# A change to a kernel

A Trainium2 kernel in raw Bass for eight cores. Each change is traced through the code before it is run; then its result is given, and at the end why.

## The inputs

The reference program's inputs, by name, type and shape, before any split over the cores:

~~~text
x: float32 [8, 64, 256, 4]
x_txt: int32 [8, 77]
L0_tok_Wq_w: float32 [64, 64]
L0_tok_Wq_b: float32 [64]
L0_tok_Wk_w: float32 [64, 64]
L0_tok_Wk_b: float32 [64]
L0_tok_Wv_w: float32 [64, 64]
L0_tok_Wv_b: float32 [64]
L0_tok_w_bias: float32 [256, 256]
L0_tok_out_w: float32 [256, 256]
L0_tok_out_b: float32 [256]
L0_tok_ln_g: float32 [256]
L0_tok_ln_b: float32 [256]
L0_tok_local_mask: bool [256, 256]
L0_txt_emb_table: float32 [50257, 64]
L0_txt_conv_w: float32 [3, 64, 64]
L0_txt_conv_b: float32 [64]
L0_txt_spos0: float32 [64, 64]
L0_txt_spos1: float32 [64, 64]
L0_attn_q_proj_weight: float32 [256, 256]
L0_attn_k_proj_weight: float32 [256, 256]
L0_attn_v_proj_weight: float32 [256, 256]
L0_attn_o_proj_weight: float32 [256, 256]
L0_ffn_w_gate: int32 [768, 256]
L0_ffn_w_up: int32 [768, 256]
L0_ffn_w_down: int32 [256, 768]
~~~

## The kernel

This version passes the check below. Parts that the changes do not touch are left out, as marked.

~~~python
from contextlib import ExitStack
import numpy as np
import concourse.bass as bass
from concourse import mybir
CORES = 8
F, L, H4 = 64, 256, 4
MODEL = H4 * F
T = 77
S = L + T
HEADS, HD = 16, 16
HIDDEN = 768
P = 128
CH = MODEL // P
HC = HIDDEN // P
TILES = [(0, P), (P, P), (2 * P, T)]
QT = S // 3
QTE = QT + QT % 2
QW = [S, S - P, T]
QOFF = [0, S, 2 * S - P]
PW = sum(QW)
SB = -(-S // 32)
EPS = 1e-5
MASKED = -1e30
HSCALE = 0.5
WARM, WARM_NORM, WARM_FFN = (3, 3, 2), (6, 2), 7
HPAIRS = HEADS // 2
STK = 64
GROUPS = HEADS // 4
BIG = 256.0
BY_TENSOR = (0, 1)
FIRST = {1: [("W", 0, 0), ("W", 0, 1), ("W", 1, 0), ("W", 1, 1)]}
BETWEEN = {3: [("W", 2, 0)], 5: [("V", 0, 1), ("V", 0, 2)], 7: [("V", 1, 1), ("T", 6, 0), ("V", 1, 2)]}
AFTER = {3: [("W", 2, 1)], 4: [("V", 0, 0)], 6: [("V", 1, 0)]}
def _step(i):
    units = [("T", i - 2, 0)] if i >= 2 else []
    units += [("M", i, 1)] + FIRST.get(i, []) + [("X", i - 1, 0)]
    if i >= 2:
        units += [("T", i - 2, 1)]
    units += BETWEEN.get(i, [])
    if i + 1 < HPAIRS:
        units += [("M", i + 1, 0)]
    return units + AFTER.get(i, [])
UNITS = [("P", 1, 0), ("Q", 0, 0), ("K", 0, 0), ("Q", 1, 0), ("K", 1, 0), ("M", 0, 0), ("M", 0, 1), ("M", 1, 0),
         ("P", 1, 1), ("P", 1, 2)]
# ... lines 45 to 48 left out
def place(unit):
    kind, pr, f = unit
    if kind == "P":
        return (0, 3)[pr]
    if kind == "M":
        return 1 if f else (0, 2)[pr % 2]
    return (0, 2)[f] if pr >= HPAIRS - 2 else (2, 0)[(pr + f) % 2]
def read_out(unit):
    kind, pr, f = unit
    return {"P": ("low_ready", 2 * pr + 2), "M": ("row_max", 2 * pr + f + 1),
            "T": ("exp_done", 3 * pr + 2 * f + 1)}[kind]
FFN_ORDER = (2, 0, 1)
def build(nc, x_mix, x_flat, tokens, pos, wkvq, wbt, maskt, outw, rows3,
          emb, convw, spos, wqkv_t, wo_t, select, fourth, shift_rows, wgu, wd, out):
    f32, bf16, f16 = mybir.dt.float32, mybir.dt.bfloat16, mybir.dt.float16
    i32, u8 = mybir.dt.int32, mybir.dt.uint8
    ALU, ACT, AX = mybir.AluOpType, mybir.ActivationFunctionType, mybir.AxisListType
    ctx = ExitStack()
    with ctx:
        def sb(name, shape, dt=f32):
            return ctx.enter_context(nc.sbuf_tensor(name, shape, dt))
# ... lines 70 to 77 left out
        tok_sb = sb("tok_sb", [T, 1], i32)
        pos_sb = sb("pos_sb", [T, F])
        emb_sb = sb("emb_sb", [T, F])
        conv_sb = sb("conv_sb", [F + 1, 3, F])
        spos_sb = sb("spos_sb", [P, F])
        xcT = sb("xcT", [F + 1, T + 2])
# ... lines 84 to 87 left out
        selT = sb("selT", [P, T])
        xs = sb("xs", [P, 2, 2, P])
        xf = sb("xf", [P, 2, MODEL])
        xfb = sb("xfb", [P, 2, MODEL])
        wkvq_sb = sb("wkvq_sb", [P, 5 * F + 1])
        pick = sb("pick", [P, P], bf16)
        bias_parts = sb("bias_parts", [P, 2 * F], bf16)
# ... lines 95 to 97 left out
        mask_sb = sb("mask_sb", [P, 2, L], u8)
        wbm = sb("wbm", [P, 2, L])
        ew = sb("ew", [P, 2, L])
        outw_sb = sb("outw_sb", [P, CH, MODEL])
        rows_sb = sb("rows_sb", [P, 3, MODEL])
# ... lines 103 to 111 left out
        st_f, mv_f, ve_f, rs_f = sb("st_f", [P, 3, 6]), sb("mv_f", [P, 3, 2]), sb("ve_f", [P, 3]), sb("rs_f", [P, 3])
        wqkv_sb = sb("wqkv_sb", [P, 3, CH, MODEL])
        wo_sb = sb("wo_sb", [P, 2, MODEL])
        sel_sb = sb("sel_sb", [P, 4, 4, P], f16)
        shift_sb = sb("shift_sb", [P, 1])
        xln = sb("xln", [P, 3, MODEL])
        xlnT = sb("xlnT", [P, CH, S])
        q_hi, q_lo, k_hi, k_lo = (sb(n, [P, CH, S], f16) for n in ("q_hi", "q_lo", "k_hi", "k_lo"))
        QS = sb("QS", [P, HPAIRS, S + S % 2], f16)
        KS = sb("KS", [P, HPAIRS, S + S % 2], f16)
        V = sb("V", [P, 3, HEADS, 2 * HD])
# ... lines 123 to 137 left out
        hTl = sb("hTl", [P, HC, S], f16)
        ost = sb("ost", [P, 3, MODEL])
        wgu_sb = sb("wgu_sb", [P, 2, CH, HIDDEN], f16)
        wd_sb = sb("wd_sb", [P, HC, MODEL], f16)
        turned_rows = nc.dram_tensor("stack_rows", (2, 2, P, 4, S), f16).ap()
        ones = nc.const_aps.tensor(1.0, [P, 512], bf16)
        PAIRS = [ctx.enter_context(nc.psum_tensor(f"banks{i}", [P, 1024], f32)) for i in range(4)]
        bank = [PAIRS[i // 2][:, 512 * (i % 2):512 * (i % 2) + 512] for i in range(8)]
        VALUES = (bank[0][:, 0:MODEL], bank[1][:, 0:MODEL], bank[7][:, 0:MODEL])
        RES = (bank[2][:, 0:MODEL], bank[2][:, MODEL:2 * MODEL], bank[6][:, 0:MODEL])
        def stack_bank(u):
            return (bank[2:4], bank[4:6])[u[1]]["QK".index(u[0])]
        WV = (bank[7], bank[7], bank[3], bank[0])
        MAXIMA = bank[6][:, 0:3 * QTE // 2].bitcast(f16)
        XFT = (bank[7], bank[4], bank[3])
        DEN = ((bank[5], bank[6]), (bank[0], bank[1]))
        NUM = (bank[7], bank[2])
        ROWS = (slice(0, F), slice(F, P))
        def by_head(a):
            return a.rearrange("p (q r d) -> p r q d", q=2, r=2)
        def keys_values(t, kv):
            return PAIRS[t].rearrange("p (r z q w d) -> p r z q w d", r=2, z=2, q=2, w=2)[:, :, 0, :, kv, :]
        LAST = (slice(0, P), slice(P, S))
        STACK_ROWS = (slice(P // 2, P), slice(0, P))
        MIX_AT, ATT_AT = (0, 2), (1, 3, 4)
        STEPS = ((0, 1), (1, 3), (3, 5))
        LAST_BLOCKS = ((2 * P // 32, SB), (0, 2 * P // 32))
        GATE_UP = (bank[0:2], bank[4:6])
        DOWN = (bank[2], bank[3], bank[6])
        XT = bank[3:6]
        names = """loaded_tok loaded_x loaded_x_rest loaded_wkvq loaded_wb loaded_mask xfb_ready loaded_text loaded_xf loaded_rows
        loaded_outw loaded_qkv loaded_sel loaded_shift loaded_wo loaded_ffw consts_ready mask_consts zeros_ready gathered
        dve_consts picked bias_split half_bias mix_consts ew_ready
        kv_mm q_mm ek_ready ekv_ready tq_ready sg_ready den_mm num_mm den_inverse gate_by_den y_ready mixout_mm
        mix_bn mix_aggr mix_gain eps_ready rstd_ready resid_ready text_step text_shifted text_tr text_mm text_act
        att_bn att_aggr att_applied
        xt_tr xt_copied xt_copied_last qk_mm high_ready low_ready stack_mm first_queries stacked
        v_mm v_ready row_max_mm row_max maxima_ready
        mt_tr shifted st_mm exp_done selected pv_mm sums_turned sums_inverted weighed joined oproj_mm resid_kept
        ffn_bn ffn_aggr ffn_eps ffn_rstd ffn_applied fxt_tr
        fx_hi fx_lo gate_mm up_mm tanh_done a_ready h_ready h_hi h_lo h_last h_hi_last h_lo_last
        down_mm final_ready out_stored""".split()
        names += ["fourth_rows", "rows_out_0", "rows_out_1", "stacks_2", "stacks_4", "stacks_6"]
        s = {n: ctx.enter_context(nc.semaphore(n)) for n in names}
        block = ctx.enter_context(nc.Block())
        @block.sync
        def _(sp):
            def load(dst, src, name):
                sp.dma_start(dst, src).then_inc(s[name], 16)
            load(xs[:, 0, :, :], x_mix[:, 0, :, :], "loaded_x")
            load(xs[:, 1, :, :], x_mix[:, 1, :, :], "loaded_x_rest")
            load(mask_sb[:, :, :], maskt, "loaded_mask")
            load(pos_sb[:, :], pos, "loaded_text")
            load(conv_sb[:, :, :], convw, "loaded_text")
            load(rows_sb[:, :, :], rows3, "loaded_rows")
            load(xf[:, :, :], x_flat, "loaded_xf")
            load(outw_sb[:, :, :], outw, "loaded_outw")
            load(spos_sb[:, :], spos, "loaded_text")
            load(shift_sb[:, :], shift_rows, "loaded_shift")
            for c in range(2):
                rows = STACK_ROWS[c]
                for qk in range(2):
                    load(turned_rows[c, qk, rows, 3, :], fourth[qk, rows, :], "fourth_rows")
            sp.wait_ge(s["gathered"], 16)
            load(wqkv_sb[:, :, :, :], wqkv_t, "loaded_qkv")
            load(sel_sb[:, :, :, :], select, "loaded_sel")
            load(wo_sb[:, :, :], wo_t, "loaded_wo")
            def rows_out(c):
                rows = STACK_ROWS[c]
                count = rows.stop - rows.start
                for halved, parts in (("high_ready", ((q_hi, slice(0, 2), 2), (k_hi, slice(0, 4, 2), 2))),
                                      ("low_ready", ((q_lo, slice(2, 3), 1), (k_lo, slice(1, 2), 1)))):
                    for qk, (src, slots, n) in enumerate(parts):
                        sp.wait_ge(s[halved], 2 * c + qk + 1)
                        sp.dma_start(turned_rows[c, qk, rows, slots, :],
                                     src[rows, c, :].unsqueeze(1).to_broadcast([count, n, S])) \
                            .then_inc(s[f"rows_out_{c}"], 16)
            def stacks_in(c, pr):
                sp.wait_ge(s["fourth_rows"], 64)
                sp.wait_ge(s[f"rows_out_{c}"], 64)
                row = 2 * HD * (pr % 4)
                for qk, stack in enumerate((QS, KS)):
                    sp.dma_start(stack[:, pr:pr + 2, 0:S],
                                 turned_rows[c, qk, row:row + 4 * HD, :, :].rearrange("(r i) s w -> (i s) r w", r=2)) \
                        .then_inc(s[f"stacks_{pr}"], 16)
            rows_out(0)
            stacks_in(0, 2)
            rows_out(1)
            stacks_in(1, 4)
            stacks_in(1, 6)
            sp.wait_ge(s["final_ready"], 2)
            sp.dma_start(out[0:2 * P, :].rearrange("(t p) m -> p t m", t=2), ost[:, 0:2, :]) \
                .then_inc(s["out_stored"], 16)
            sp.wait_ge(s["final_ready"], 3)
            sp.dma_start(out[2 * P:S, :], ost[0:T, 2, :]).then_inc(s["out_stored"], 16)
            sp.wait_ge(s["out_stored"], 32)
        @block.gpsimd
        def _(pool):
            g = nc.gpsimd
            g.memset(ident[:, :], 0.0).then_inc(s["consts_ready"], 1)
            g.memset(ident_h[:, :], 0.0).then_inc(s["consts_ready"], 1)
            pool.wait_ge(s["consts_ready"], 2)
            for m in (ident, ident_h):
                g.affine_select(out=m[:, :], in_=m[:, :], compare_op=ALU.not_equal, fill=1.0, base=0,
                                pattern=[[-1, P]], channel_multiplier=1).then_inc(s["consts_ready"], 1)
            g.memset(nhalf[:, :], -0.5)
            g.memset(half[:, :], 0.5).then_inc(s["consts_ready"], 1)
            g.memset(eye[:, :, :], 0.0).then_inc(s["mask_consts"], 1)
            g.memset(causal[:, :, :], 0.0).then_inc(s["mask_consts"], 1)
            pool.wait_ge(s["mask_consts"], 2)
            for r in ROWS:
                g.affine_select(out=eye[r, :, :], in_=eye[r, :, :], compare_op=ALU.not_equal, fill=1.0, base=0,
                                pattern=[[F, 2], [-1, QT]], channel_multiplier=1).then_inc(s["mask_consts"], 1)
                g.affine_select(out=causal[r, :, :], in_=causal[r, :, :], compare_op=ALU.is_ge, fill=MASKED, base=0,
                                pattern=[[F, 2], [-1, QT]], channel_multiplier=1).then_inc(s["mask_consts"], 1)
            pool.wait_ge(s["mask_consts"], 6)
            pool.wait_ge(s["loaded_tok"], 16)
            g.indirect_dma_start(emb_sb[:, :], None, emb, bass.IndirectOffsetOnAxis(tok_sb[:, 0:1], 0)) \
                .then_inc(s["gathered"], 16)
            g.memset(V[:, :, :, :], 0.0).then_inc(s["zeros_ready"], 1)
            pool.wait_ge(s["zeros_ready"], 1)
# ... lines 259 to 261 left out
            def biased_input(t):
                pool.wait_ge(s["loaded_xf"], 16)
                pool.wait_ge(s["loaded_rows"], 16)
                g.tensor_tensor(xfb[:, t, :], xf[:, t, :], rows_sb[:, 0, :], ALU.add).then_inc(s["xfb_ready"], 1)
            def gate(t, c):
                pool.wait_ge(s["den_inverse"], CH * t + c + 1)
                r = slice(P * t, P * t + P)
                g.tensor_tensor(gd[:, c, r], rden[:, c, r], sg[:, c, r], ALU.mult).then_inc(s["gate_by_den"], 1)
            def inverse_roots(n):
                pool.wait_ge(s["eps_ready"], n + 1)
                a, b = STEPS[n]
                g.tensor_tensor(rs_x[:, a:b], ve_x[:, a:b], nhalf[:, 0:b - a], ALU.pow).then_inc(s["rstd_ready"], 1)
            def ffn_inverse_root(t, count):
                rows = TILES[t][1]
                pool.wait_ge(s["ffn_eps"], count)
                g.tensor_tensor(rs_f[0:rows, t:t + 1], ve_f[0:rows, t:t + 1], nhalf[0:rows, 0:1], ALU.pow) \
                    .then_inc(s["ffn_rstd"], 1)
# ... lines 279 to 285 left out
            inverse_roots(0)
            pool.wait_ge(s["text_step"], 2)
            g.tensor_tensor(selx[:, :, :], resid[0:T, 2, :].rearrange("p (k w f) -> p k w f", k=2, w=2)[:, :, 0, :],
                            smx[:, :].unsqueeze(2).to_broadcast([T, 2, F]), ALU.subtract).then_inc(s["text_shifted"], 1)
            pool.dma_start(wgu_sb[:, :, :, :], wgu).then_inc(s["loaded_ffw"], 16)
            inverse_roots(1)
            pool.dma_start(wd_sb[:, :, :], wd).then_inc(s["loaded_ffw"], 16)
            inverse_roots(2)
            def split_max(pr):
                pool.wait_ge(s["row_max"], 2 * pr + 2)
                if pr >= 2:
                    pool.wait_ge(s["mt_tr"], pr - 1)
                m = mx[0:QT, pr, :, :]
                hi, lo = (mhl[0:QT, pr % 2, :, :].rearrange("p t (e w) -> p t e w", e=2)[:, :, :, 3 + 4 * n]
                          for n in range(2))
                g.tensor_scalar(hi, m, -1.0 / BIG, None, ALU.mult).then_inc(s["maxima_ready"], 1)
                pool.wait_ge(s["maxima_ready"], 3 * pr + 1)
                g.tensor_scalar(mbig[0:QT, :, :], hi, BIG, None, ALU.mult).then_inc(s["maxima_ready"], 1)
                pool.wait_ge(s["maxima_ready"], 3 * pr + 2)
                g.tensor_tensor(lo, m, mbig[0:QT, :, :], ALU.add).then_inc(s["maxima_ready"], 1)
            for u in UNITS:
                kind, pr, f = u
                if kind == "M" and f == 1:
                    split_max(pr)
                if kind != "T":
                    continue
                for kt in ((0,), (1, 2))[f]:
                    rows = TILES[kt][1]
                    pool.wait_ge(s["exp_done"], 3 * pr + kt + 1)
                    blk = probs[0:rows, pr, :, QOFF[kt]:QOFF[kt] + rows]
                    g.affine_select(out=blk, in_=blk, compare_op=ALU.is_ge, fill=0.0, base=0,
                                    pattern=[[0, 2], [1, rows]], channel_multiplier=-1).then_inc(s["selected"], 1)
            for n, t in enumerate(FFN_ORDER):
                ffn_inverse_root(t, n + 1)
            for c in range(HC - 1):
                pool.wait_ge(s["h_hi"], c + 1)
                g.tensor_tensor(hTl[:, c, :], hh[:, c % 2, :], hTh[:, c, :], ALU.subtract).then_inc(s["h_lo"], 1)
        @block.scalar
        def _(act):
            a = nc.scalar
            act.dma_start(tok_sb[:, :], tokens).then_inc(s["loaded_tok"], 16)
            act.dma_start(wkvq_sb[:, :], wkvq).then_inc(s["loaded_wkvq"], 16)
            act.dma_start(wb_sb[:, :, :], wbt).then_inc(s["loaded_wb"], 16)
            a.activation(wake[0:1, :], ones[0:1, 0:1], ACT.Exp).then_inc(s["ew_ready"], 1)
            act.wait_ge(s["loaded_wkvq"], 16)
            a.copy(bias_parts[:, :], wkvq_sb[:, 3 * F:5 * F]).then_inc(s["bias_split"], 1)
            a.activation(half_bq[:, :], wkvq_sb[:, 5 * F:5 * F + 1], ACT.Copy, scale=0.5).then_inc(s["half_bias"], 1)
            for t in range(2):
                act.wait_ge(s["kv_mm"], t + 1)
                a.activation(by_head(ekv[:, t, 1, :]), keys_values(t, 0), ACT.Exp) \
                    .then_inc(s["ek_ready"], 1)
            act.wait_ge(s["mix_consts"], 1)
            a.activation(ew[:, :, :], wbm[:, :, :], ACT.Exp).then_inc(s["ew_ready"], 1)
            act.wait_ge(s["q_mm"], 1)
            act.wait_ge(s["half_bias"], 1)
            a.activation(tq[:, :, :], bank[4].rearrange("p (c l) -> p c l", c=CH), ACT.Tanh,
                         bias=half_bq[:, 0:1], scale=0.5) \
                .then_inc(s["tq_ready"], 1)
            act.wait_ge(s["consts_ready"], 5)
            act.wait_ge(s["tq_ready"], 1)
            a.activation(sg[:, :, :], tq[:, :, :], ACT.Identity, bias=half[:, 0:1], scale=0.5) \
                .then_inc(s["sg_ready"], 1)
            act.wait_ge(s["loaded_shift"], 16)
            act.wait_ge(s["text_tr"], 1)
            act.wait_ge(s["dve_consts"], 2)
            a.copy(xcT[0:F, 2:T + 2], bank[5][0:F, 0:T]).then_inc(s["text_act"], 1)
            text = resid[0:T, 2, :].rearrange("p (k w f) -> p k w f", k=2, w=2)
            act.wait_ge(s["text_mm"], 1)
            a.copy(text[:, 1, 0, :], bank[6][0:T, 0:F]).then_inc(s["text_act"], 1)
            act.wait_ge(s["text_shifted"], 1)
            a.activation(selx[:, :, :], selx[:, :, :], ACT.Exp).then_inc(s["text_act"], 1)
            act.wait_ge(s["text_tr"], 2)
            a.copy(selT[:, :], bank[5][:, P:P + T]).then_inc(s["text_act"], 1)
            act.wait_ge(s["text_step"], 4)
            act.wait_ge(s["text_mm"], 2)
            for k, src in enumerate((bank[6][0:T, F:2 * F], bank[5][0:T, L:L + F])):
                a.activation(text[:, k, 1, :], src, ACT.Copy, scale=srec[:, k:k + 1]).then_inc(s["text_act"], 1)
            for n in range(2):
                t0, rows = TILES[n]
                act.wait_ge(s["xt_tr"], n + 1)
                a.copy(xlnT[:, :, t0:t0 + rows], XT[n][:, 0:CH * P].rearrange("p (c w) -> p c w", c=CH)[:, :, 0:rows]) \
                    .then_inc(s["xt_copied"], 1)
            def high_halves(pr):
                for qk, dst in enumerate((q_hi, k_hi)):
                    act.wait_ge(s["qk_mm"], 2 * pr + qk + 1)
                    a.copy(dst[:, pr, :], PAIRS[(0, 3)[pr]][:, 512 * qk:512 * qk + S]).then_inc(s["high_ready"], 1)
            def query_stack(pr, src):
                act.wait_ge(s["stack_mm"], 2 * BY_TENSOR.index(pr) + 1)
                a.copy(QS[:, pr, 0:S], src[:, 0:S]).then_inc(s["stacked"], 1)
            def key_stack(pr, src):
                act.wait_ge(s["stack_mm"], 2 * BY_TENSOR.index(pr) + 2)
                a.activation(KS[:, pr, 0:S], src[:, 0:S], ACT.Identity, bias=shift_sb[:, 0:1]).then_inc(s["stacked"], 1)
            def value_copies(t):
                act.wait_ge(s["v_mm"], t + 1)
                rows = TILES[t][1]
                for b in range(2):
                    last = a.copy(V[0:rows, t, :, :].rearrange("p (c b j) w -> p c b j w", b=2, j=4)
                                  [:, :, b, :, HD * b:HD * b + HD],
                                  VALUES[t][0:rows, :].rearrange("p (c b j d) -> p c b j d", b=2, j=4, d=HD)[:, :, b])
                last.then_inc(s["v_ready"], 1)
            high_halves(0)
            act.wait_ge(s["zeros_ready"], 3)
            for u in UNITS:
                kind, pr, f = u
                if kind == "Q" and pr:
# ... lines 391 to 397 left out
                elif kind == "T":
                    pair = PAIRS[place(u)]
                    act.wait_ge(s["st_mm"], 2 * pr + f + 1)
                    for kt in ((0,), (1, 2))[f]:
                        rows, off = TILES[kt][1], (0, 0, QW[1])[kt]
                        a.activation(probs[0:rows, pr, :, QOFF[kt]:QOFF[kt] + QW[kt]],
                                     pair[0:rows, :].rearrange("p (e w) -> p e w", e=2)[:, :, off:off + QW[kt]],
                                     ACT.Exp, scale=HD ** -0.5).then_inc(s["exp_done"], 1)
            for n, t in enumerate(FFN_ORDER):
                t0, rows = TILES[t]
# ... lines 408 to 427 left out
        def _(dve):
# ... lines 429 to 436 left out
            v.memset(mhl[:, :, :, :], 0.0).then_inc(s["dve_consts"], 1)
            bias = wkvq_sb[:, 3 * F:5 * F]
            dve.wait_ge(s["loaded_wkvq"], 16)
            dve.wait_ge(s["bias_split"], 1)
# ... lines 441 to 446 left out
            v.tensor_tensor(bias_parts[F + 32:P, :], bias_rest[F + 32:P, :], bias_parts[F + 32:P, :], ALU.subtract) \
                .then_inc(s["bias_split"], 1)
            dve.wait_ge(s["loaded_wb"], 16)
            dve.wait_ge(s["loaded_mask"], 16)
            v.tensor_tensor(wbm[:, :, :], wb_sb[:, :, :], mask_sb[:, :, :], ALU.mult).then_inc(s["mix_consts"], 1)
            for t in range(2):
                dve.wait_ge(s["ek_ready"], t + 1)
                v.tensor_tensor(by_head(ekv[:, t, 0, :]), by_head(ekv[:, t, 1, :]), keys_values(t, 1), ALU.mult).then_inc(s["ekv_ready"], 1)
            xe_x1 = resid[0:T, 2, :].rearrange("p (k w f) -> p k w f", k=2, w=2)
            def average(t, c):
                r = slice(P * t, P * t + P)
                dve.wait_ge(s["num_mm"], t + 1)
                dve.wait_ge(s["gate_by_den"], CH * t + c + 1)
                v.tensor_tensor(yT[:, c, r], gd[:, c, r], NUM[t][:, P * c:P * c + P], ALU.mult).then_inc(s["y_ready"], 1)
            def invert(t, c):
                dve.wait_ge(s["den_mm"], CH * t + c + 1)
                v.reciprocal(rden[:, c, P * t:P * t + P], DEN[t][c][:, 0:P]) \
                    .then_inc(s["den_inverse"], 1)
            class Norm:
                def __init__(self, name, st, mv, ve, rs):
                    self.name, self.st, self.mv, self.ve, self.rs = name, st, mv, ve, rs
                def sums(self, t, src):
                    rows = TILES[t][1]
                    v.bn_stats(self.st[0:rows, t, :], src).then_inc(s[self.name + "_bn"], 1)
                def moments(self, t, count):
                    rows = TILES[t][1]
                    dve.wait_ge(s[self.name + "_bn"], count)
                    v.bn_aggr(self.mv[0:rows, t, :], self.st[0:rows, t, :]).then_inc(s[self.name + "_aggr"], 1)
                def add_eps(self, t, tiles):
                    rows = TILES[t][1]
                    dve.wait_ge(s[self.name + "_aggr"], tiles)
                    v.tensor_scalar(self.ve[0:rows, t:t + 1], self.mv[0:rows, t, 1:2], EPS, None, ALU.add) \
                        .then_inc(s[self.name + "_eps"], 1)
                def apply(self, t, count, src, dst):
                    rows = TILES[t][1]
                    dve.wait_ge(s[self.name + "_rstd"], count)
                    v.tensor_scalar(dst[0:rows, t, :], src, self.mv[0:rows, t, 0:1], self.rs[0:rows, t:t + 1],
                                    ALU.subtract, ALU.mult).then_inc(s[self.name + "_applied"], 1)
            def mix_sums(t):
                dve.wait_ge(s["mixout_mm"], t + 1)
                v.bn_stats(st_m[:, t, :], bank[3 + t][:, 0:MODEL]).then_inc(s["mix_bn"], 1)
            def mix_moments(t):
                dve.wait_ge(s["mix_bn"], t + 1)
                v.bn_aggr(mv_x[:, MIX_AT[t], :], st_m[:, t, :]).then_inc(s["mix_aggr"], 1)
            def gain(t):
                dve.wait_ge(s["mix_aggr"], t + 1)
                v.scalar_tensor_tensor(out=hg[:, t, :], in0=bank[3 + t][:, 0:MODEL], scalar=mv_x[:, MIX_AT[t], 0:1],
                                       in1=rows_sb[:, 1, :], op0=ALU.subtract, op1=ALU.mult).then_inc(s["mix_gain"], 1)
            def shift(t):
                dve.wait_ge(s["rstd_ready"], t + 1)
                dve.wait_ge(s["mix_gain"], t + 1)
                v.scalar_tensor_tensor(out=resid[:, t, :], in0=hg[:, t, :], scalar=rs_x[:, MIX_AT[t]:MIX_AT[t] + 1],
                                       in1=rows_sb[:, 2, :], op0=ALU.mult, op1=ALU.add).then_inc(s["resid_ready"], 1)
            def att_sums(t):
                rows = TILES[t][1]
                if t < 2:
                    dve.wait_ge(s["resid_ready"], t + 1)
                else:
                    dve.wait_ge(s["text_act"], 6)
                v.bn_stats(st_a[0:rows, t, :], resid[0:rows, t, :]).then_inc(s["att_bn"], 1)
            def att_moments(t):
                rows = TILES[t][1]
                dve.wait_ge(s["att_bn"], t + 1)
                v.bn_aggr(mv_x[0:rows, ATT_AT[t], :], st_a[0:rows, t, :]).then_inc(s["att_aggr"], 1)
            def add_eps(n, mix_count, att_count):
                dve.wait_ge(s["mix_aggr"], mix_count)
                if att_count:
                    dve.wait_ge(s["att_aggr"], att_count)
                a, b = STEPS[n]
                v.tensor_scalar(ve_x[:, a:b], mv_x[:, a:b, 1], EPS, None, ALU.add).then_inc(s["eps_ready"], 1)
            def att_apply(t):
                rows, at = TILES[t][1], ATT_AT[t]
                dve.wait_ge(s["rstd_ready"], 3 if t else 2)
                v.tensor_scalar(xln[0:rows, t, :], resid[0:rows, t, :], mv_x[0:rows, at, 0:1], rs_x[0:rows, at:at + 1],
                                ALU.subtract, ALU.mult).then_inc(s["att_applied"], 1)
            invert(0, 0)
            invert(0, 1)
            average(0, 0)
            dve.wait_ge(s["loaded_text"], 48)
            dve.wait_ge(s["gathered"], 16)
            v.scalar_tensor_tensor(out=xe_x1[:, 0, 0, :], in0=emb_sb[:, :], scalar=float(F) ** 0.5, in1=pos_sb[:, :],
                                   op0=ALU.mult, op1=ALU.add).then_inc(s["text_step"], 1)
            average(0, 1)
# ... lines 530 to 565 left out
            def low_halves(c):
                pair = PAIRS[(0, 3)[c]]
                for qk, (hi, lo) in enumerate(((q_hi, q_lo), (k_hi, k_lo))):
                    dve.wait_ge(s["high_ready"], 2 * c + qk + 1)
                    v.tensor_tensor(lo[:, c, :], pair[:, 512 * qk:512 * qk + S], hi[:, c, :], ALU.subtract) \
                        .then_inc(s["low_ready"], 1)
            def row_max(u, pair):
                _, pr, f = u
                dve.wait_ge(s["row_max_mm"], 2 * pr + f + 1)
                both = pair[0:QT, :].rearrange("p (e w) -> p e w", e=2)
                for t, off in (((0, 0), (1, QT)), ((2, 0),))[f]:
                    last = v.tensor_reduce(mx[0:QT, pr, t, :], both[:, :, off:off + QT * (t + 1)], axis=AX.X,
                                           op=ALU.max)
                last.then_inc(s["row_max"], 1)
            def shift_queries(pr):
                dve.wait_ge(s["mt_tr"], pr + 1)
                q3 = QS[:, pr, 0:S].rearrange("p (t w) -> p t w", t=3)
                v.tensor_tensor(q3, q3, MAXIMA.rearrange("p (t w) -> p t w", t=3)[:, :, 0:QT], ALU.add) \
                    .then_inc(s["shifted"], 1)
            def turn(g):
                dve.wait_ge(s["pv_mm"], g + 1)
                if g >= 2:
                    dve.wait_ge(s["weighed"], g - 1)
                v.transpose(turned[:, g % 2, :, :], WV[g][:, 0:32 * SB].rearrange("p (b c) -> p b c", c=32)) \
                    .then_inc(s["sums_turned"], 1)
            def invert_sums(g):
                dve.wait_ge(s["sums_turned"], g + 1)
                v.reciprocal(inverse[:, g % 2, :], turned[:, g % 2, :, HD * (1 - g % 2)]) \
                    .then_inc(s["sums_inverted"], 1)
            def weigh(g):
                dve.wait_ge(s["sums_inverted"], g + 1)
                b = HD * (g % 2)
                v.tensor_tensor(weighed[:, g // 2, :, b:b + HD], turned[:, g % 2, :, b:b + HD],
                                inverse[:, g % 2, :].unsqueeze(2).to_broadcast([P, SB, HD]), ALU.mult) \
                    .then_inc(s["weighed"], 1)
            def turn_back(c, blocks):
                dve.wait_ge(s["weighed"], 2 * c + 2)
                b0, b1 = blocks
                v.transpose(oh[:, c, 32 * b0:32 * b1].rearrange("p (b c) -> p b c", c=32),
                            weighed[:, c, b0:b1, :]).then_inc(s["joined"], 1)
# ... lines 606 to 634 left out
            def attended(t):
                return RES[t][0:TILES[t][1], :]
            def ffn_sums(t, parts):
                dve.wait_ge(s["oproj_mm"], parts)
                ffn.sums(t, attended(t))
            def low_half(n):
                t0, rows = TILES[FFN_ORDER[n]]
                dve.wait_ge(s["fx_hi"], n + 1)
                v.tensor_tensor(xfl[:, :, t0:t0 + rows],
                                XFT[n][:, 0:CH * P].rearrange("p (c w) -> p c w", c=CH)[:, :, 0:rows],
                                xfh[:, :, t0:t0 + rows], ALU.subtract).then_inc(s["fx_lo"], 1)
            ffn_sums(2, 1)
            ffn.moments(2, 1)
            ffn_sums(0, 3)
            ffn.add_eps(2, 1)
            ffn.moments(0, 2)
            ffn_sums(1, 3)
            ffn.add_eps(0, 2)
            ffn.moments(1, 3)
            ffn.add_eps(1, 3)
            ffn.apply(2, 1, attended(2), xlnf)
            ffn.apply(0, 2, attended(0), xlnf)
            ffn.apply(1, 3, attended(1), xlnf)
            low_half(0)
            low_half(1)
            low_half(2)
            for c in range(HC):
                gate, up = GATE_UP[c % 2]
                dve.wait_ge(s["tanh_done"], c + 1)
                v.scalar_tensor_tensor(out=ag[:, c % 2, :], in0=tg[:, c % 2, :], scalar=1.0, in1=gate[:, 0:S],
                                       op0=ALU.add, op1=ALU.mult).then_inc(s["a_ready"], 1)
                dve.wait_ge(s["a_ready"], c + 1)
                dve.wait_ge(s["up_mm"], c + 1)
                if c >= 2:
                    dve.wait_ge(s["h_lo"], c - 1)
                for n, r in enumerate((slice(0, S),) if c < HC - 1 else LAST):
                    v.scalar_tensor_tensor(out=hh[:, c % 2, r], in0=ag[:, c % 2, r], scalar=HSCALE / (2 * 127.0 ** 2),
                                           in1=up[:, r], op0=ALU.mult, op1=ALU.mult) \
                        .then_inc(s["h_ready" if c < HC - 1 else "h_last"], 1)
            for n, r in enumerate(LAST):
                dve.wait_ge(s["h_hi_last"], n + 1)
                v.tensor_tensor(hTl[:, HC - 1, r], hh[:, (HC - 1) % 2, r], hTh[:, HC - 1, r], ALU.subtract) \
                    .then_inc(s["h_lo_last"], 1)
            for t, (_, rows) in enumerate(TILES):
                dve.wait_ge(s["down_mm"], t + 1)
                v.scalar_tensor_tensor(out=ost[0:rows, t, :], in0=DOWN[t][0:rows, 0:MODEL],
                                       scalar=1.0 / (127.0 * HSCALE), in1=resid[0:rows, t, :],
                                       op0=ALU.mult, op1=ALU.add).then_inc(s["final_ready"], 1)
        @block.tensor
        def _(pe):
            mm, tr = nc.tensor.matmul, nc.tensor.transpose
            def keep_warm(dst, n):
                for _ in range(n):
                    mm(dst, ones[:, 0:P], ones, start=True, stop=True)
            for b, n in zip((7, 0, 3), WARM):
                keep_warm(bank[b], n)
            pe.wait_ge(s["picked"], 3)
            pe.wait_ge(s["loaded_wkvq"], 16)
            for t, name in enumerate(("loaded_x", "loaded_x_rest")):
                pe.wait_ge(s[name], 16)
                for hp in range(2):
                    for r, half_bank in zip(ROWS, bank[2 * t:2 * t + 2]):
                        mm(half_bank[:, P * hp:P * hp + P], xs[r, t, hp, :], wkvq_sb[r, 0:2 * F],
                           start=(hp == 0), stop=False, skip_group_check=True)
            pe.wait_ge(s["bias_split"], 4)
            for t in range(2):
                for half_bank in bank[2 * t:2 * t + 2]:
                    last = mm(half_bank[:, 0:2 * P], pick[:, :],
                              bias_parts[:, :].unsqueeze(1).to_broadcast([P, 2, P]),
                              start=False, stop=True, skip_group_check=True)
                last.then_inc(s["kv_mm"], 1)
            for hp in range(2):
                for r in ROWS:
                    last = mm(bank[4][r, L * hp:L * hp + L].rearrange("p (t l) -> p t l", t=2),
                              wkvq_sb[r, 2 * F:3 * F], xs[r, :, hp, :], start=True, stop=True)
            last.then_inc(s["q_mm"], 1)
            def average(dst, nd, t, c):
                for kt in range(2):
                    last = mm(dst, ekv[:, kt, nd, P * c:P * c + P], ew[:, kt, P * t:P * t + P],
                              start=(kt == 0), stop=(kt == 1))
                return last
            def denominators(t):
                for c in range(CH):
                    average(DEN[t][c][:, 0:P], 1, t, c).then_inc(s["den_mm"], 1)
            def numerators(t):
                for c in range(CH):
                    last = average(NUM[t][:, P * c:P * c + P], 0, t, c)
                last.then_inc(s["num_mm"], 1)
            pe.wait_ge(s["ew_ready"], 2)
            pe.wait_ge(s["ek_ready"], 2)
            denominators(0)
            pe.wait_ge(s["ekv_ready"], 2)
            numerators(0)
            denominators(1)
            numerators(1)
            pe.wait_ge(s["consts_ready"], 4)
            pe.wait_ge(s["text_step"], 1)
            tr(bank[5][0:F, 0:T], resid[0:T, 2, 0:F], ident[0:T, 0:T]).then_inc(s["text_tr"], 1)
            def mixer_out(t):
                pe.wait_ge(s["xfb_ready"], t + 1)
                mm(bank[3 + t][:, 0:MODEL], ident[:, :], xfb[:, t, :], start=True, stop=False)
                for c in range(CH):
                    pe.wait_ge(s["y_ready"], CH * t + c + 1)
                    last = mm(bank[3 + t][:, 0:MODEL], yT[:, c, P * t:P * t + P], outw_sb[:, c, :],
                              start=False, stop=(c == CH - 1))
                last.then_inc(s["mixout_mm"], 1)
            pe.wait_ge(s["loaded_outw"], 16)
            mixer_out(0)
            pe.wait_ge(s["text_act"], 1)
            for tap in range(3):
                last = mm(bank[6][0:T, 0:F], xcT[:, tap:tap + T], conv_sb[:, tap, :], start=(tap == 0), stop=(tap == 2))
            last.then_inc(s["text_mm"], 1)
            pe.wait_ge(s["tq_ready"], 1)
            mixer_out(1)
            pe.wait_ge(s["text_act"], 3)
            tr(bank[5][:, P:P + T], selx[:, :, :].rearrange("p k f -> p (k f)"), ident[0:T, 0:T]) \
                .then_inc(s["text_tr"], 1)
            pe.wait_ge(s["text_act"], 4)
            for k, dst in enumerate((bank[6][0:T, F:2 * F], bank[5][0:T, L:L + F])):
                last = mm(dst, selT[F * k:F * k + F, :], spos_sb[F * k:F * k + F, :], start=True, stop=True)
            last.then_inc(s["text_mm"], 1)
            keep_warm(bank[7], WARM_NORM[0])
            def project(dst, qk, c, t0, cols):
                for kc in range(CH):
                    last = mm(dst[:, t0:t0 + cols], wqkv_sb[:, qk, kc, P * c:P * c + P], xlnT[:, kc, t0:t0 + cols],
                              start=(kc == 0), stop=(kc == CH - 1))
                return last
            def values(t, kc):
                t0, rows = TILES[t]
                dst = VALUES[t]
                last = mm(dst[0:rows, :], xlnT[:, kc, t0:t0 + rows], wqkv_sb[:, 2, kc, :], start=(kc == 0),
                          stop=(kc == CH - 1), skip_group_check=True)
                if kc == CH - 1:
                    last.then_inc(s["v_mm"], 1)
            pe.wait_ge(s["loaded_qkv"], 16)
            def columns(n):
                pe.wait_ge(s["att_applied"], n + 1)
                rows = TILES[n][1]
                for c in range(CH):
                    last = tr(XT[n][:, P * c:P * c + rows], xln[0:rows, n, P * c:P * c + P], ident[0:rows, 0:rows])
                last.then_inc(s["xt_tr"], 1)
            def first_projections(n, qk):
                if n < 2:
                    pe.wait_ge(s["xt_copied"], n + 1)
                else:
                    pe.wait_ge(s["xt_copied_last"], 1)
                last = project(PAIRS[0][:, 512 * qk:512 * qk + S], qk, 0, *TILES[n])
                if n == 2:
                    last.then_inc(s["qk_mm"], 1)
            def projections(c, t, qk):
                last = project(PAIRS[3][:, 512 * qk:512 * qk + S], qk, c, *TILES[t])
                if t == 2:
                    last.then_inc(s["qk_mm"], 1)
# ... lines 788 to 794 left out
            for n in range(1, 3):
                for qk in range(2):
                    first_projections(n, qk)
            def stack(pr, qk, dst):
                hi, lo = ((q_hi, q_lo), (k_hi, k_lo))[qk]
                c = pr // 4
                pe.wait_ge(s["high_ready"], 2 * c + qk + 1)
                mm(dst[:, 0:S], sel_sb[:, pr % 4, 2 * qk, :], hi[:, c, :], start=True, stop=False)
                pe.wait_ge(s["low_ready"], 2 * c + qk + 1)
                mm(dst[:, 0:S], sel_sb[:, pr % 4, 2 * qk + 1, :], lo[:, c, :], start=False, stop=True) \
                    .then_inc(s["stack_mm"], 1)
            def scores_by_query(u, pair):
# ... lines 807 to 813 left out
                for n, (t, off) in enumerate((((0, 0), (1, QT)), ((2, 0),))[f]):
                    for e in range(2):
                        dst, r = pair[0:QT, 512 * e:512 * e + 512], slice(STK * e, STK * e + STK)
                        mm(dst[:, off:off + QT * (t + 1)], QS[r, pr, QT * t:QT * t + QT], KS[r, pr, 0:QT * (t + 1)],
                           start=(n == 0), stop=False, skip_group_check=True)
                for h in range(2):
                    for e in range(2):
                        dst, r = pair[0:QT, 512 * e:512 * e + S], slice(STK * e, STK * e + STK)
                        if f == 0:
                            at = dst.rearrange("p (b w) -> p b w", b=3)[:, 0:3:2, :]
                            mask = causal[r, h, :].unsqueeze(1).to_broadcast([STK, 2, QT])
                        else:
                            at, mask = dst[:, 2 * QT:S], causal[r, h, :]
                        last = mm(at, eye[r, h, :], mask, start=False, stop=(h == 1), skip_group_check=True)
                last.then_inc(s["row_max_mm"], 1)
            def maxima_to_rows(u):
                pr = u[1]
                pe.wait_ge(s["maxima_ready"], 3 * pr + 3)
                if pr:
                    pe.wait_ge(s["shifted"], pr)
                else:
                    pe.wait_ge(s["low_ready"], 4)
                for t in range(3):
                    last = tr(MAXIMA[:, QTE * t:QTE * t + QT], mhl[0:QT, pr % 2, t, :],
                              ident_h[0:QT, 0:QT])
                last.then_inc(s["mt_tr"], 1)
            def scores_by_key(u, pair):
                _, pr, f = u
                pe.wait_ge(s["shifted"], pr + 1)
                for n, kt in enumerate(((0,), (1, 2))[f]):
                    t0, rows = TILES[kt]
                    for e in range(2):
                        r = slice(STK * e, STK * e + STK)
                        off = 512 * e + (0, 0, QW[1])[kt]
                        last = mm(pair[0:rows, off:off + QW[kt]], KS[r, pr, t0:t0 + rows], QS[r, pr, t0:S],
                                  start=(n == 0), stop=True, skip_group_check=True)
                last.then_inc(s["st_mm"], 1)
            def weighted_values(u):
                _, g, kt = u
                t0, rows = TILES[kt]
                pe.wait_ge(s["selected"], 3 * (2 * g + 1) + kt + 1)
                for j in range(4):
                    last = mm(WV[g][32 * j:32 * j + 32, t0:S], V[0:rows, kt, 4 * g + j, :],
                              probs[0:rows, 2 * g + j // 2, j % 2, QOFF[kt]:QOFF[kt] + QW[kt]],
                              start=(kt == 0), stop=(kt == len(TILES) - 1), skip_group_check=True)
                if kt == len(TILES) - 1:
                    last.then_inc(s["pv_mm"], 1)
            def residual_tokens(t):
                rows = TILES[t][1]
                mm(RES[t][0:rows, :], ident[0:rows, 0:rows], resid[0:rows, t, :], start=(t != 1), stop=False,
                   skip_group_check=True)
            def out_projection(g, f):
                pe.wait_ge(s["joined"], 3 - f if g else 1)
                for t in ((0, 1), (2,))[f]:
                    t0, rows = TILES[t]
                    last = mm(RES[t][0:rows, :], oh[:, g // 2, t0:t0 + rows], wo_sb[:, g // 2, :], start=False,
                              stop=(g == 2), skip_group_check=True)
                    if g == 2:
                        last.then_inc(s["oproj_mm"], 1)
            pe.wait_ge(s["loaded_sel"], 16)
            pe.wait_ge(s["loaded_wo"], 16)
            pe.wait_ge(s["mask_consts"], 6)
            holder = {0: ("P", 0, 2)}
            for u in UNITS:
# ... lines 878 to 884 left out
                if kind == "P":
                    for qk in range(2):
                        if (f, qk) != (0, 0):
                            projections(pr, f, qk)
                elif kind in "QK":
                    stack(pr, "QK".index(kind), stack_bank(u))
# ... lines 891 to 921 left out
            def ffn_columns(n):
                t = FFN_ORDER[n]
                rows = TILES[t][1]
                pe.wait_ge(s["ffn_applied"], n + 1)
                for c in range(CH):
                    last = tr(XFT[n][:, P * c:P * c + rows], xlnf[0:rows, t, P * c:P * c + P], ident[0:rows, 0:rows])
                last.then_inc(s["fxt_tr"], 1)
            def first_chunk(n, x, halved):
                t0, rows = TILES[FFN_ORDER[n]]
                pe.wait_ge(s[halved], n + 1)
                for gu, done in enumerate(("gate_mm", "up_mm")):
                    for kc in range(CH):
                        last = mm(GATE_UP[0][gu][:, t0:t0 + rows], wgu_sb[:, gu, kc, 0:P], x[:, kc, t0:t0 + rows],
                                  start=(kc == 0 and x is xfh), stop=(kc == CH - 1 and x is xfl), skip_group_check=True)
                    if n == 2 and x is xfl:
                        last.then_inc(s[done], 1)
# ... lines 938 to 947 left out
            def ffn_product(dst, gu, c, name):
                for kc in range(CH):
                    for x in (xfh, xfl):
                        last = mm(dst[:, 0:S], wgu_sb[:, gu, kc, P * c:P * c + P], x[:, kc, :],
                                  start=(kc == 0 and x is xfh), stop=(kc == CH - 1 and x is xfl))
                last.then_inc(s[name], 1)
            for c in range(1, HC + 3):
# ... lines 955 to 963 left out
                if c >= 3:
                    k = c - 3
                    def down(x, t):
                        t0, rows = TILES[t]
                        return mm(DOWN[t][0:rows, 0:MODEL], x[:, k, t0:t0 + rows], wd_sb[:, k, :],
                                  start=(k == 0 and x is hTh), stop=(k == HC - 1 and x is hTl), skip_group_check=True)
                    if k < HC - 1:
                        for x, done in ((hTh, "h_hi"), (hTl, "h_lo")):
# ... lines 972 to 981 left out
def kernel(**inputs):
# ... lines 983 to 986 left out
    def halves(w):
        return w.T.reshape(-1, P, w.shape[0]).transpose(1, 0, 2)
    select = np.zeros((4, 2, HD, 4, 4, 2, HD, 4), np.float16)
    pairs, dims = np.arange(4)[:, None], np.arange(HD)[None, :]
    for which, slots in enumerate(((0, 1), (2,), (0, 2), (1,))):
        for slot in slots:
            for e in range(2):
                select[pairs, e, dims, pairs, which, e, dims, slot] = 1.0
    shift_rows = np.zeros((2, HD, 4, 1), np.float32)
    shift_rows[:, 0, 3] = BIG
    shift_rows[:, 1, 3] = -1.0
    fourth = np.zeros((2, 4, 2, HD, S), np.float16)
    fourth[1, :, :, 0, :] = BIG
    fourth[1, :, :, 1, :] = -1.0
    depth = F // 2
    angle = np.arange(T, dtype=np.float32)[:, None] * \
        (np.float32(1.0) / np.float32(2500) ** (np.arange(depth, dtype=np.float32)[None, :] / np.float32(depth)))
    pos = np.concatenate([np.sin(angle), np.cos(angle)], -1).astype(np.float32)
    conv = np.concatenate([x["L0_txt_conv_w"].transpose(1, 0, 2), np.zeros((1, 3, F), np.float32)], 0)
    conv[F, 2, :] = x["L0_txt_conv_b"]
    wo = x["L0_attn_o_proj_weight"].T.reshape(2, 2, 4, HD, MODEL).transpose(2, 1, 3, 0, 4)
    kv_bias = np.concatenate([x["L0_tok_Wk_b"], x["L0_tok_Wv_b"]])
    wkvq = np.concatenate([np.tile(np.concatenate([x[f"L0_tok_W{n}_w"].T for n in "kvq"], 1), (2, 1)),
                           np.broadcast_to(kv_bias[None], (P, 2 * F)), np.tile(x["L0_tok_Wq_b"], 2)[:, None]], 1)
    shared = dict(
        pos=pos, wkvq=wkvq,
        wbt=halves(x["L0_tok_w_bias"]), maskt=halves(x["L0_tok_local_mask"]),
        outw=x["L0_tok_out_w"].reshape(CH, P, MODEL).transpose(1, 0, 2),
        rows3=np.broadcast_to(np.stack([x["L0_tok_out_b"], x["L0_tok_ln_g"], x["L0_tok_ln_b"]])[None],
                              (P, 3, MODEL)),
        emb=x["L0_txt_emb_table"], convw=conv,
        spos=np.concatenate([x["L0_txt_spos0"], x["L0_txt_spos1"]], 0),
        wqkv_t=np.stack([halves(x[f"L0_attn_{n}_proj_weight"]) for n in "qkv"], 1),
        wo_t=wo.reshape(P, 2, MODEL),
        select=select.reshape(P, 4, 4, P), shift_rows=shift_rows.reshape(P, 1),
        fourth=fourth.reshape(2, P, S),
        wgu=np.stack([halves(x["L0_ffn_w_gate"]), halves(x["L0_ffn_w_up"])], 1),
        wd=halves(x["L0_ffn_w_down"]),
# ... lines 1025 to 1037 left out
    for name, a in sent[0].items():
        dt = mb.dt.uint8 if a.dtype == bool else mb.dt.from_np(a.dtype)
        args[name[3:]] = nc.dram_tensor(name, a.shape, dt, kind="ExternalInput").ap()
    args["out"] = nc.dram_tensor("out", (S, MODEL), mb.dt.float32, kind="ExternalOutput").ap()
    build(nc, **args)
    r = run_bass_kernel_spmd(nc, sent, core_ids=list(range(CORES)))
    return np.stack([r.results[core]["out"] for core in range(CORES)])
~~~

## The check

Each version is built for the chip and then run in the instruction-level simulator with its race detector on. The run must end, and the outputs must be finite and agree with the reference within bounds. A version can fail by a data race, a semaphore race, a deadlock, NaN or inf, wrong values, a read of memory that it has not written, or a refusal by the build. The simulator fills memory that was never written with NaN and refuses most reads of bytes that still belong to an earlier tile. The race detector takes semaphore waits and drains, with what follows from them, as order. Queue order serves between TensorE's matmuls and transposes, except in the row-tile case below; on another engine it does not order a compute instruction's write after an earlier compute instruction's read, whatever the distance. It also counts as data races, when nothing orders them, two engines on one PSUM bank and 32-partition quadrant, reads included; two matmuls from different row tiles of one tiling mode into one bank and quadrant; and two Pool instructions in which different Q7 cores both read or both write the same 16 partitions, the cores being counted from each operand's start partition. A wait on an engine's compute instruction covers its earlier compute instructions. Most reads of SBUF or PSUM bytes last written under another tensor's name are refused, padding included.

## Change 1, to the kernel above

~~~diff
--- before.py
+++ after.py
@@ -187,21 +187,22 @@
             load(xs[:, 0, :, :], x_mix[:, 0, :, :], "loaded_x")
             load(xs[:, 1, :, :], x_mix[:, 1, :, :], "loaded_x_rest")
             load(mask_sb[:, :, :], maskt, "loaded_mask")
-            load(pos_sb[:, :], pos, "loaded_text")
-            load(conv_sb[:, :, :], convw, "loaded_text")
+            load(shift_sb[:, :], shift_rows, "loaded_shift")
+            sp.wait_ge(s["loaded_wb"], 16)
             load(rows_sb[:, :, :], rows3, "loaded_rows")
             load(xf[:, :, :], x_flat, "loaded_xf")
             load(outw_sb[:, :, :], outw, "loaded_outw")
+            load(pos_sb[:, :], pos, "loaded_text")
+            load(conv_sb[:, :, :], convw, "loaded_text")
             load(spos_sb[:, :], spos, "loaded_text")
-            load(shift_sb[:, :], shift_rows, "loaded_shift")
+            sp.wait_ge(s["gathered"], 16)
+            load(wqkv_sb[:, :, :, :], wqkv_t, "loaded_qkv")
+            load(sel_sb[:, :, :, :], select, "loaded_sel")
+            load(wo_sb[:, :, :], wo_t, "loaded_wo")
             for c in range(2):
                 rows = STACK_ROWS[c]
                 for qk in range(2):
                     load(turned_rows[c, qk, rows, 3, :], fourth[qk, rows, :], "fourth_rows")
-            sp.wait_ge(s["gathered"], 16)
-            load(wqkv_sb[:, :, :, :], wqkv_t, "loaded_qkv")
-            load(sel_sb[:, :, :, :], select, "loaded_sel")
-            load(wo_sb[:, :, :], wo_t, "loaded_wo")
             def rows_out(c):
                 rows = STACK_ROWS[c]
                 count = rows.stop - rows.start
@@ -335,7 +336,9 @@
                 a.activation(by_head(ekv[:, t, 1, :]), keys_values(t, 0), ACT.Exp) \
                     .then_inc(s["ek_ready"], 1)
             act.wait_ge(s["mix_consts"], 1)
-            a.activation(ew[:, :, :], wbm[:, :, :], ACT.Exp).then_inc(s["ew_ready"], 1)
+            for t in range(2):
+                r = slice(P * t, P * t + P)
+                a.activation(ew[:, :, r], wbm[:, :, r], ACT.Exp).then_inc(s["ew_ready"], 1)
             act.wait_ge(s["q_mm"], 1)
             act.wait_ge(s["half_bias"], 1)
             a.activation(tq[:, :, :], bank[4].rearrange("p (c l) -> p c l", c=CH), ACT.Tanh,
@@ -696,6 +699,12 @@
                     for r, half_bank in zip(ROWS, bank[2 * t:2 * t + 2]):
                         mm(half_bank[:, P * hp:P * hp + P], xs[r, t, hp, :], wkvq_sb[r, 0:2 * F],
                            start=(hp == 0), stop=False, skip_group_check=True)
+            def queries(hp):
+                for r in ROWS:
+                    last = mm(bank[4][r, L * hp:L * hp + L].rearrange("p (t l) -> p t l", t=2),
+                              wkvq_sb[r, 2 * F:3 * F], xs[r, :, hp, :], start=True, stop=True)
+                return last
+            queries(0)
             pe.wait_ge(s["bias_split"], 4)
             for t in range(2):
                 for half_bank in bank[2 * t:2 * t + 2]:
@@ -703,11 +712,7 @@
                               bias_parts[:, :].unsqueeze(1).to_broadcast([P, 2, P]),
                               start=False, stop=True, skip_group_check=True)
                 last.then_inc(s["kv_mm"], 1)
-            for hp in range(2):
-                for r in ROWS:
-                    last = mm(bank[4][r, L * hp:L * hp + L].rearrange("p (t l) -> p t l", t=2),
-                              wkvq_sb[r, 2 * F:3 * F], xs[r, :, hp, :], start=True, stop=True)
-            last.then_inc(s["q_mm"], 1)
+            queries(1).then_inc(s["q_mm"], 1)
             def average(dst, nd, t, c):
                 for kt in range(2):
                     last = mm(dst, ekv[:, kt, nd, P * c:P * c + P], ew[:, kt, P * t:P * t + P],
@@ -725,6 +730,7 @@
             denominators(0)
             pe.wait_ge(s["ekv_ready"], 2)
             numerators(0)
+            pe.wait_ge(s["ew_ready"], 3)
             denominators(1)
             numerators(1)
             pe.wait_ge(s["consts_ready"], 4)
~~~

### Trace

1. Hunks in order.
 - Sync queue: `shift_sb` moves forward; a new `sp.wait_ge(s["loaded_wb"], 16)` stands before `rows_sb`; `pos_sb` and `conv_sb` move behind `outw_sb`; the `gathered` wait and the wqkv/sel/wo loads move ahead of the four `fourth` writes to DRAM.
 - Scalar: the `ew` exponential becomes two, over columns 0:128 and 128:256, so `ew_ready` ends at 3 instead of 2.
 - Tensor: `queries(hp)` is defined, and `queries(0)` runs before `bias_split` 4.
 - Tensor: `queries(1)` stays after the bias matmuls and carries `q_mm`.
 - Tensor: `pe.wait_ge(s["ew_ready"], 3)` precedes `denominators(1)`.

2. Can the new `loaded_wb` wait close a cycle? Its producer is the third scalar-queue DMA, behind only `tok_sb` and `wkvq_sb`, none of which waits. One DMA gives 16. DVE waits on the same value, and a second waiter consumes nothing. Sync therefore always gets past.

3. Can the `gathered` wait, now ahead of `fourth`, hang? Pool reaches the gather after its own `consts_ready` 2, `mask_consts` 2 and 6, and `loaded_tok` 16. Counts: `mask_consts` gets 2 memsets plus 2×2 selects = 6. Nothing there needs a sync load. The `fourth` writes are awaited only by `sp.wait_ge(s["fourth_rows"], 64)` in `stacks_in`, later on the same queue; 4 × 16 = 64 still holds.

4. Does any reader of a moved load rely on its former place?
 - `pos_sb`: DVE waits `loaded_text` 48, the total of three loads, so order within the three is irrelevant. An intermediate value is not used in the printed code.
 - `conv_sb`: PE waits `text_act` 1, which follows `text_tr` 1, then `text_step` 1, then the 48.
 - `spos_sb`: `text_act` 4 is further down that chain.
 - `shift_sb`: scalar waits `loaded_shift` 16.
 - `rows_sb`, `xf`: Pool waits both; DVE's `gain` follows `mixout_mm`, which follows `xfb_ready`.
 - `outw_sb`, wqkv, sel, wo: PE waits each semaphore by name.
 The Trainium skill's DMA page says placement on one queue orders no completion; here every reader is tied by a semaphore, so reordering costs nothing.

5. The `ew` split. `ew_ready` values: wake 1, columns 0:128 of both kt 2, columns 128:256 of both kt 3. All three come from scalar, an in-order engine, and no other printed line increments it. `denominators(0)` and `numerators(0)` read `ew[:, kt, P * t:P * t + P]` with t = 0: kt 0 and kt 1, columns 0:128. Both kt are in the first activation, because the slice keeps the middle dimension whole. So 2 suffices.

6. Does PE reading half 0 race with scalar writing half 1? Per partition, half 0 is elements 0–127 and 256–383; half 1 is 128–255 and 384–511. Spans interleave but no byte is shared. `denominators(1)` and `numerators(1)` read half 1 after the wait for 3. Input `wbm` is complete at `mix_consts` 1. Operands are fp32 SBUF in and out, legal for ACTIVATE.

7. Can scalar get stuck before increment 3? Both activations precede `q_mm`; they need `kv_mm` 2 (via `ek_ready`) and `mix_consts` 1. PE gives `kv_mm` before it waits on `ew_ready`. No cycle.

8. `queries(0)` inputs: it reads `xs[r, :, 0, :]`, both t. The preceding loop has waited `loaded_x` and `loaded_x_rest`, and `loaded_wkvq` was awaited ahead of it. Nothing needs the bias: tanh adds `half_bq`.

9. Bank 4: was anything there? Warmups go to banks 7, 0, 3; projections to 0–3. Row tile 0:64 writes output partitions 0:64, row tile 64:128 writes 64:128. So different row tiles hit different quadrants. `queries(1)` repeats the same row-tile/quadrant pairing in columns 256:512.

10. Does `queries(1)` with `start=True` damage `queries(0)`? The Trainium skill's PSUM page says `first_mm` clears bits over the bank and quadrants, not data. The hp 0 products are finished and nothing adds to them. Open groups in banks 0–3 are in other banks, so the later `pick` matmuls still accumulate there.

11. `q_mm` sits on the last matmul of `queries(1)`; `return last` gives r = 64:128. The TensorE page says matmuls complete in program order, so it covers all four. Scalar reads bank 4 only afterwards. During the gap scalar reads banks 0–3 after `kv_mm`, while `queries(1)` writes bank 4: no shared bank. `mixer_out(1)` still waits `tq_ready`.

12. `denominators(1)` overwrites banks 0 and 1 after `ekv_ready` 2, whose DVE reads follow scalar's; the extra wait only tightens this. DVE lines 441–446 and others are left out and not judged.

13. Weighing: no fault found. The riskiest access is PE reading `ew` while scalar writes its other half; disjoint columns and `pe.wait_ge(s["ew_ready"], 3)` close it. The forecast is a pass.

Verdict before the run: it passes the check (chance of passing: 93 in 100).

### Result

The version passed the check.

## Why change 1 passed

A near version deadlocked:

~~~text
DeadlockException: Deadlock detected!
simulate(): machine quiescent with 46 timeline(s) still parked — deadlock:
  core 0 I-175: parked on SemWait { wait: SyncWait { sync_type: semaphore, id: 169, ant_name: Some("exp_done"), wait_mode: sem_ge_imm, wait_value: Some(1), wait_reg: None }, receive_overhead_ns: 35 }
  core 0 I-342: parked on SemWait { wait: SyncWait { sync_type: semaphore, id: 168, ant_name: Some("st_mm"), wait_mode: sem_ge_imm, wait_value: Some(1), wait_reg: None }, receive_overhead_ns: 8 }
[cut]
~~~

From that version to this one:

~~~diff
--- before.py
+++ after.py
@@ -200,4 +200,8 @@
             load(sel_sb[:, :, :, :], select, "loaded_sel")
             load(wo_sb[:, :, :], wo_t, "loaded_wo")
+            for c in range(2):
+                rows = STACK_ROWS[c]
+                for qk in range(2):
+                    load(turned_rows[c, qk, rows, 3, :], fourth[qk, rows, :], "fourth_rows")
             def rows_out(c):
                 rows = STACK_ROWS[c]
~~~

The diff lifts the sync queue's later loads about, and the easiest thing to lose there is a producer whose only consumer is a count. `stacks_in` holds the queue at `sp.wait_ge(s["fourth_rows"], 64)`. Only `load(turned_rows[c, qk, rows, 3, :], fourth[qk, rows, :], "fourth_rows")` raises that semaphore: two values of `c` times two of `qk`, 16 each, 64. In this version the loop stands after the `wo_sb` load and before `rows_out` and `stacks_in`, so the wait is met.

The near version differs by exactly that loop. Without it `fourth_rows` stays at 0, sync stops in `stacks_in(0, 2)`, and neither the later `rows_out(1)` nor the stacks for pairs 2 to 7 nor the output stores are issued. The message shows parked waits for `exp_done` 1 and `st_mm` 1. These lie downstream, likely because PE, whose work is interleaved over pairs, stops at a stack of pair 2 or later before its first scores by key; PE's wait for `stacks_2` is not among the printed lines, and the cut message does not show sync's own wait. The rule comes from the code: a semaphore wait passes only if its increments are issued.

On a chip. No chip run of this version is shown, and a pass in the simulator leaves that open.

The trace in hindsight. The forecast was right. Step 3 decided it: it counted 4 × 16 = 64 for `fourth_rows` and placed the loads ahead of `stacks_in` on the same queue, which is what the near version lacks. Step 13 ranked another place, the split of `ew`, as riskiest; that reading closed too, by `pe.wait_ge(s["ew_ready"], 3)`.

Step 5 says "no other printed line increments it" of `ew_ready`; the printed lines bear this out, with the wake activation and the two halves giving 3. 

The pass settles the doubt of step 12 about the DVE lines left out, as far as the simulator goes.

To carry over. When a change moves a loop of loads along a queue, recount the increments that each later wait on that semaphore needs, and check that the loop still stands, whole, before that wait on the same queue.
